# A change to a kernel

A Trainium2 kernel in raw Bass. Each change is traced through the code before it is run; then its result is given, and at the end why.

## The inputs

The reference program's inputs, by name, type and shape:

~~~text
L0_attn_hidden_states: float32 [2, 512, 256]
L0_attn_Wq: float32 [256, 256]
L0_attn_Wk: float32 [256, 256]
L0_attn_Wv: float32 [256, 256]
L0_attn_Wb: float32 [256, 16]
L0_attn_bb: float32 [16]
L0_attn_Wo: float32 [256, 256]
L0_ffn_gate_w: float32 [64, 256]
L0_ffn_w_gate: float32 [64, 96, 256]
L0_ffn_w_up: float32 [64, 96, 256]
L0_ffn_w_down: float32 [64, 256, 96]
L1_attn_Wq: float32 [256, 256]
L1_attn_bq: float32 [256]
L1_attn_Wk: float32 [256, 256]
L1_attn_bk: float32 [256]
L1_attn_Wv: float32 [256, 256]
L1_attn_bv: float32 [256]
L1_attn_Wo: float32 [256, 256]
L1_attn_bo: float32 [256]
L1_ffn_gate_w: float32 [8, 256]
L1_ffn_w1: float32 [8, 512, 256]
L1_ffn_w2: float32 [8, 256, 512]
L1_ffn_w3: float32 [8, 512, 256]
~~~

## The kernel

This version passes the check below. Parts that the changes do not touch are left out, as marked.

~~~python
from contextlib import ExitStack
import numpy as np
import concourse.bass as bass
from concourse import mybir
ALU = mybir.AluOpType
ACT = mybir.ActivationFunctionType
F32 = mybir.dt.float32
BF16 = mybir.dt.bfloat16
U32 = mybir.dt.uint32
I32 = mybir.dt.int32
AX = mybir.AxisListType
P = 128
N, D = 1024, 256
NT = N // P
KT = D // P
T = 512
H, HD = 16, 16
# ... lines 18 to 27 left out
SCALE = HD ** -0.5
EPS = 1e-5
E0, F0, K0 = 64, 96, 8
# ... lines 31 to 39 left out
def build_kernel(nc, a, out):
    with ExitStack() as ctx:
        def sb(name, shape, dt=F32):
            return ctx.enter_context(nc.sbuf_tensor(name, shape, dt))
        def sem(name):
            return ctx.enter_context(nc.semaphore(name))
        scores = ctx.enter_context(nc.psum_tensor("scores", [P, 2, 3 * 512], F32))
        misc = ctx.enter_context(nc.psum_tensor("misc", [P, 2, 512], F32))
        X = sb("X", [P, NT, D])
        xnT = sb("xnT", [P, KT, N])
# ... lines 50 to 56 left out
        identf = cf[:, 0:128]
# ... lines 58 to 60 left out
        onesf = cf[:, 1160:1161]
# ... lines 62 to 69 left out
        s_var, s_std, s_xn = sem("variance"), sem("std"), sem("xn_tile")
        s_tr, s_xnT = sem("transposed"), sem("xnT_quarter")
# ... lines 72 to 91 left out
            def link(ins):
                count[0] += 1
                ins.then_inc(s, 1)
                eng.wait_ge(s, count[0])
            return link
        def dve_norm(dve, link, n, xn, tiles=range(NT)):
            lo, hi = tiles.start, tiles.stop
            for t in tiles:
                ins = nc.vector.bn_stats(stats[:, t, :], X[:, t, :])
            link(ins)
            for t in tiles:
                ins = nc.vector.bn_aggr(mv[:, t, :], stats[:, t, :])
            ins.then_inc(s_var, 1)
            dve.wait_ge(s_std, n + 1)
            link(nc.vector.reciprocal(rstd[:, lo:hi], std[:, lo:hi]))
            for t in tiles:
                nc.vector.tensor_scalar(xn[:, t, :], X[:, t, :], mv[:, t, 0:1], rstd[:, t:t + 1],
                                        ALU.subtract, ALU.mult).then_inc(s_xn, 1)
        def act_std(act, n, tiles=range(NT)):
            lo, hi = tiles.start, tiles.stop
            act.wait_ge(s_var, n + 1)
            nc.scalar.activation(std[:, lo:hi], mv[:, lo:hi, 1], ACT.Sqrt, bias=eps[:, 0:1]).then_inc(s_std, 1)
        def pe_transposes(pe, n, src, ready, pairs=range(NT // 2)):
            for p in pairs:
                ready(p)
                if 4 * n + p - 1 > 0:
                    pe.wait_ge(s_xnT, 4 * n + p - 1)
                for k in range(KT):
                    for t in range(2):
                        c = (2 * k + t) * P
                        ins = nc.tensor.transpose(misc[:, p % 2, c:c + P],
                                                  src[:, 2 * p + t, k * P:(k + 1) * P], identf)
                ins.then_inc(s_tr, 1)
        def act_transposes(act, n, pairs=range(NT // 2)):
            for p in pairs:
                act.wait_ge(s_tr, 4 * n + p + 1)
                nc.scalar.copy(xnT[:, :, 2 * P * p:2 * P * (p + 1)],
                               misc[:, p % 2, :].rearrange("p (k n) -> p k n", k=KT)).then_inc(s_xnT, 1)
        def xn_ready(pe, l):
            return lambda p: pe.wait_ge(s_xn, NT * l + 2 * p + 2)
        with ExitStack() as att:
            def sba(name, shape, dt=F32):
                return att.enter_context(nc.sbuf_tensor(name, shape, dt))
# ... lines 135 to 222 left out
            with nc.Block() as block:
                @block.tensor
                def _(pe):
                    pe.wait_ge(s_w, 16 * 8)
                    pe_transposes(pe, 0, AO, xn_ready(pe, 0))
                    pe.wait_ge(s_xnT, 4)
                    def project(w):
                        c, (hg, b) = w % 2, unit(w // 2)
                        if w >= 3:
                            pe.wait_ge(s_rf, w)
                        for rot in range(2):
                            to = scores[:, w, rot * 512:rot * 512 + T] if w < 2 else misc[:, rot, :]
                            for k in range(KT):
                                ins = nc.tensor.matmul(to, wqk[:, 2 * c + rot, k, hg * P:(hg + 1) * P],
                                                       xnT[:, k, b * T:(b + 1) * T],
                                                       start=(k == 0), stop=(k == KT - 1))
                        ins.then_inc(s_pj, 1)
# ... lines 240 to 305 left out
                    def turn_g(u):
                        pe.wait_ge(s_ng, u + 1)
                        nc.tensor.transpose(scores[0:GH * NI, 1, 1024:1024 + P], ng[:], identf).then_inc(s_gt, 1)
# ... lines 309 to 326 left out
                    def join(u, q):
# ... lines 328 to 332 left out
                        for h in range(GH):
                            x = h * NI + it
                            if li == 1:
                                ins = nc.tensor.matmul(misc[0:64, 1, 64 * h:64 * h + 64], T1[64:128, q % 2, h, :],
                                                       XT[64:128, x, 64:128], start=True, stop=True)
                                continue
                            for lo, hi in PAIRS:
                                if lo.start == 0:
                                    nc.tensor.matmul(misc[hi, 1, 32 * h:32 * h + 32], turned[hi, :, x],
                                                     T1[hi, q % 2, h, 0:32], start=True, stop=True, skip_group_check=True,
                                                     tile_position=(hi.start, hi.start))
                                ins = nc.tensor.matmul(misc[lo, 1, 32 * h:32 * h + 32], T1[hi, q % 2, h, 0:32],
# ... lines 345 to 347 left out
                    def solve(u):
                        last = u + 1 == UNITS
                        for it in range(NI):
                            if it:
                                pe.wait_ge(s_uv, 4 * u + it)
                                for hh in range(2):
                                    for jt in range(it):
                                        for g in range(4):
                                            h = 4 * hh + g
                                            ins = nc.tensor.matmul(misc[32 * g:32 * g + 32, 0, hh * P:(hh + 1) * P],
# ... lines 358 to 364 left out
                                for hh in range(2):
                                    ins = nc.tensor.transpose(misc[:, 0, hh * P:(hh + 1) * P],
                                                              bankT[:, hh * P:(hh + 1) * P], identf)
                                ins.then_inc(s_st1, 1)
                            pe.wait_ge(s_r, 4 * u + it + 1)
                            for hh in range(2):
                                for g in range(4):
                                    h = 4 * hh + g
                                    ins = nc.tensor.matmul(misc[32 * g:32 * g + 32, 1, hh * P:(hh + 1) * P],
# ... lines 374 to 382 left out
                            for hh in range(2):
                                ins = nc.tensor.transpose(misc[:, 1, hh * P:(hh + 1) * P],
                                                          bankT[:, 256 + hh * P:256 + (hh + 1) * P], identf)
                            ins.then_inc(s_ut, 1)
                    def attend(u, hh):
                        pe.wait_ge(s_fa, use(1, u) + 4 * (hh + 1))
                        for jt in range(NI):
                            for g in range(4):
                                h, o = 4 * hh + g, OFF[jt]
                                ins = nc.tensor.matmul(misc[32 * g:32 * g + 32, hh, jt * P:T], U[:, jt, h, :],
                                                       Eu(u)[:, h, o:o + T - jt * P], start=(jt == 0),
                                                       stop=(jt == NI - 1), skip_group_check=True)
                        ins.then_inc(s_o, 1)
                    def turn_outputs(u, hh):
                        pe.wait_ge(s_oc, 2 * u + hh + 1)
                        for it in range(NI):
                            ins = nc.tensor.transpose(misc[:, hh, it * P:(it + 1) * P], bankT[:, it * P:(it + 1) * P], identf)
# ... lines 400 to 410 left out
                    project(2)
                    pe.wait_ge(s_mr, 2)
                    key_scores(0, [0, 1])
                    project(3)
                    key_scores(0, [2, 3, 4])
                    project(4)
                    key_scores(0, [5, 6, 7])
                    project(5)
                    project(6)
                    denominators(0)
                    project(7)
# ... lines 422 to 471 left out
                    pe_transposes(pe, 1, AO, lambda p: pe.wait_ge(s_ao, 2 * UNITS))
                    pe.wait_ge(s_xnT, 8)
                    pe.wait_ge(s_wol, 16)
                    for t in range(NT):
                        if t >= 2:
                            pe.wait_ge(s_xw, t - 1)
                        for k in range(KT):
                            ins = nc.tensor.matmul(misc[:, t % 2, 0:D], xnT[:, k, t * P:(t + 1) * P],
# ... lines 480 to 482 left out
                def _(dve):
# ... lines 484 to 487 left out
                    dve_norm(dve, link, 0, AO)
# ... lines 489 to 491 left out
                    def rotate_and_split(w):
                        dve.wait_ge(s_pj, w + 1)
                        a0, a1 = ropes[:, 0, :], ropes[:, 1, :]
                        straight, swapped = (scores[:, w, 0:T], scores[:, w, 512:512 + T]) if w < 2 else (misc[:, 0, :], misc[:, 1, :])
                        nc.vector.tensor_tensor(a0, straight, cosT, ALU.mult)
                        ins = nc.vector.tensor_tensor(a1, swapped, sinT, ALU.mult)
                        link(ins)
                        nc.vector.sem_inc(s_rf, 1)
                        link(nc.vector.tensor_tensor(a0, a0, a1, ALU.add))
# ... lines 501 to 510 left out
                    link(nc.vector.tensor_tensor(bcol, bcol, bb[:].unsqueeze(1).to_broadcast([P, NT, H]), ALU.add))
                    def maxima(u, m, slot):
                        c, h = m // 8, m % 8
                        dve.wait_ge(s_sa, 16 * u + m + 1)
                        nc.vector.tensor_reduce(bm[:, c, h, :],
                                                scores[:, slot, 0:WIDE].rearrange("p (a n) -> p a n", n=P),
                                                AX.X, ALU.max).then_inc(s_fd, 1)
# ... lines 518 to 520 left out
                        for it in range(NI):
                            first = ROWAT[it] // P
                            ins = nc.vector.tensor_reduce(
                                nm[:, c, :].rearrange("p (h i) -> p h i", i=NI)[:, :, it],
                                bm[:, c, :, first:first + it + 1], AX.X, ALU.max, negate=True)
# ... lines 526 to 549 left out
                    def scale(u):
# ... lines 551 to 557 left out
                        link(nc.vector.scalar_tensor_tensor(
                            out=ng[:].rearrange("p (h i) -> p h i", i=NI),
                            in0=den[:].rearrange("p (h i) -> p h i", i=NI), scalar=-1.0, in1=beta,
                            op0=ALU.mult, op1=ALU.mult))
# ... lines 562 to 569 left out
                    def invert(u):
                        link(nc.vector.tensor_tensor(
                            LB[:], LB[:], G[:].unsqueeze(1).to_broadcast([P, SB, SB]), ALU.mult))
                        Yc = Y[:].rearrange("p (c two) i -> p two c i", two=2)
                        done = {0: inverted[0], 1: inverted[0]}
                        for k in range(SB - 1):
# ... lines 576 to 578 left out
                            for x, n in parities:
# ... lines 580 to 582 left out
                                nc.vector.tensor_tensor(
                                    part, Yc[:, x, 0:n, k:k + 1].to_broadcast([P, n, w]),
                                    LB[:, k:k + 1, k + 1:SB].to_broadcast([P, n, w]), ALU.mult).then_inc(s_inv, 1)
                                inverted[0] += 1
                                products[x] = part, inverted[0]
                            for x, n in parities:
# ... lines 589 to 591 left out
                                nc.vector.tensor_tensor(below, below, part, ALU.add).then_inc(s_inv, 1)
# ... lines 593 to 599 left out
                    def scaled_sums(u, q):
# ... lines 601 to 605 left out
                        g_ = ng[:].rearrange("p (h i) -> p h i", i=NI)[:, :, it].unsqueeze(2)
                        for hi in (slice(64, 128),) if li else (PAIRS[0][1], PAIRS[1][1]):
                            ins = nc.vector.tensor_tensor(
                                T1[hi, q % 2, :, 0:n], misc[hi, 0, 0:GH * n].rearrange("p (h n) -> p h n", h=GH),
                                g_[hi].to_broadcast([hi.stop - hi.start, GH, n]), ALU.mult)
                        ins.then_inc(s_t1, 1)
                    def solved(u):
                        hg, b = unit(u)
                        for it in range(NI):
                            v = VB[:, b * NI + it, hg * P:(hg + 1) * P].rearrange("p (h d) -> p h d", d=HD)
                            g_ = ng[:].rearrange("p (h i) -> p h i", i=NI)[:, :, it].unsqueeze(2).to_broadcast([P, GH, HD])
                            r = R[:, :, 0:HD]
                            if it:
                                dve.wait_ge(s_s, 3 * u + it)
                                nc.vector.tensor_copy(bankT[:, 0:256], misc[:, 0, 0:256]).then_inc(s_sn, 1)
                                dve.wait_ge(s_st1, 3 * u + it)
                                link(nc.vector.tensor_tensor(
                                    r, misc[:, 0, 0:2 * P].rearrange("p (h d) -> p h d", d=32)[:, :, 0:HD], g_, ALU.mult))
                                nc.vector.tensor_tensor(r, r, v, ALU.add).then_inc(s_r, 1)
# ... lines 625 to 627 left out
                            nc.vector.tensor_copy(bankT[:, 256:512], misc[:, 1, 0:256]).then_inc(s_un, 1)
# ... lines 629 to 631 left out
                            nc.vector.tensor_copy(U[:, it, :, 0:HD],
                                                  misc[:, 1, 0:2 * P].rearrange("p (h d) -> p h d", d=32)[:, :, 0:HD]
                                                  ).then_inc(s_uv, 1)
                    def outputs(u):
                        hg, b = unit(u)
                        for hh in range(2):
                            dve.wait_ge(s_ot, 2 * u + hh + 1)
                            o4 = misc[:, hh, :].rearrange("p (i g d) -> p i g d", i=NI, g=4)
# ... lines 640 to 643 left out
                            nc.vector.tensor_tensor(
                                AO[:, b * NI:(b + 1) * NI, c:c + 4 * HD].rearrange("p i (g d) -> p i g d", g=4),
                                o4[:, :, :, 0:HD], rec[:].unsqueeze(3).to_broadcast([P, NI, 4, HD]),
                                ALU.mult).then_inc(s_ao, 1)
# ... lines 648 to 671 left out
                    for t in range(NT):
                        dve.wait_ge(s_wo, t + 1)
                        nc.vector.tensor_tensor(X[:, t, :], misc[:, t % 2, 0:D], X[:, t, :], ALU.add).then_inc(s_xw, 1)
                    dve.wait_ge(s_xw, NT)
                @block.scalar
                def _(act):
                    act.wait_ge(s_eps, 1)
                    act_std(act, 0)
                    act_transposes(act, 0)
                    for t in range(NT):
                        act.wait_ge(s_v, t + 1)
                        nc.scalar.copy(VB[:, t, :], misc[:, t % 2, 0:D + H]).then_inc(s_vc, 1)
                    def rows(u, c):
# ... lines 685 to 687 left out
                        nc.scalar.copy(mrow[:, c, :], scores[0:96, c, WIDE:WIDE + 64].bitcast(BF16)).then_inc(s_mr, 1)
                    def exps(u, c, h):
                        k = use(c, u) + h
                        act.wait_ge(s_sc, k + 1)
                        nc.scalar.activation(Eu(u)[:, h, :], scores[:, k % 2, 0:WIDE], ACT.Exp,
                                             scale=SCALE).then_inc(s_fa, 1)
                    def key_softmax(u):
# ... lines 695 to 699 left out
                        for s in range(2):
                            for it in range(NI):
                                to, of = diagonal_block(u, s, it)
                                nc.scalar.copy(to, of).then_inc(s_ga, 1)
                        act.wait_ge(s_den, u + 1)
                        nc.scalar.copy(bankD[:], scores[:, 1, 0:512]).then_inc(s_dc, 1)
                    def fill_XT(u, s):
                        rows = slice(SB * s, SB * (s + 1))
                        nc.scalar.copy(XT[rows, :, rows], turned[rows].rearrange("p i e -> p e i")).then_inc(s_xt, 1)
                    def joined(u, q):
# ... lines 710 to 713 left out
                        if li == 1:
                            ins = nc.scalar.copy(xt[0:64, :, 64:128],
                                                 misc[0:64, 1, :].rearrange("p (h n) -> p h n", h=GH))
                        else:
                            nc.scalar.copy(xr[32:64, :, 0:32],
                                           misc[32:64, 1, 0:256].rearrange("p (h n) -> p h n", h=GH))
                            for lo, hi in PAIRS:
                                ins = nc.scalar.copy(xt[lo, :, hi],
                                                     misc[lo, 1, 0:256].rearrange("p (h n) -> p h n", h=GH))
                        ins.then_inc(s_lv, 1)
                    def copy_outputs(u, hh):
# ... lines 725 to 727 left out
                        nc.scalar.copy(bankT[:], misc[:, hh, :]).then_inc(s_oc, 1)
# ... lines 729 to 760 left out
                    act_transposes(act, 1)
                @block.gpsimd
                def _(pool):
# ... lines 764 to 771 left out
                    pool.wait_ge(s_xn, NT)
# ... lines 773 to 795 left out
                def _(sp):
                    sp.dma_start(X[:], a["x"].rearrange("(t p) d -> p t d", p=P)).then_inc(s_x, 16)
# ... lines 798 to 843 left out
                    sp.dma_start(X[:], a["x"].rearrange("(t p) d -> p t d", p=P)).then_inc(s_x, 16)
        w13 = sb("w13", [P, E1, KT, 2 * F1])
        w2 = sb("w2", [P, E1, FT, D])
        w1 = sb("w_lin", [P, 4, KT, D])
        bias = sb("bias_lin", [P, 3, KT])
        bo = sb("bo", [P, D])
        s_lw = sem("lin_weights")
        ig = sb("gather_slots", [P, NT, K0], U32)
        w8 = sb("w8", [P, NT, K0])
        NG = 16
        s_gb = [sem(f"gathered{j}") for j in range(NG)]
        s_acc0 = sem("row_added")
        with ExitStack() as moe:
            def sbm(name, shape, dt=F32):
                return moe.enter_context(nc.sbuf_tensor(name, shape, dt))
            xn = sbm("xn_moe", [P, NT, D])
# ... lines 860 to 869 left out
            m8 = sbm("m8", [P, NT, K0])
            V8g = sbm("V8g", [P, NT, K0])
            V8s = sbm("V8s", [P, NT, K0])
            isc = sbm("scatter_slots", [P, NT, K0], U32)
# ... lines 874 to 877 left out
            sg = xn[:, 0:2].rearrange("p t d -> p (t d)")[:, 0:4 * F0].rearrange("p (j t f) -> p j t f", j=2, t=2)
            hid = xn[:, 2:4].rearrange("p t d -> p (t d)")[:, 0:4 * F0].rearrange("p (j t f) -> p j t f", j=2, t=2)
# ... lines 880 to 896 left out
            with nc.Block() as block:
                @block.tensor
                def _(pe):
                    pe_transposes(pe, 2, xn, xn_ready(pe, 1))
                    pe.wait_ge(s_xnT, 12)
                    pe.wait_ge(s_gw, 16)
                    for t in range(NT):
                        for k in range(KT):
                            ins = nc.tensor.matmul(scores[:, 0, t * E0:(t + 1) * E0], xnT[:, k, t * P:(t + 1) * P],
# ... lines 906 to 914 left out
                    def turn(j, i):
                        pe.wait_ge(s_lx[j], (i + 1) * 16)
                        for k in range(KT):
                            for t in range(2):
                                c = (2 * k + t) * P
                                ins = nc.tensor.transpose(misc[:, j % 2, c:c + P], xg[:, j, t, k * P:(k + 1) * P], identf)
                        ins.then_inc(s_t, 1)
# ... lines 922 to 928 left out
                    def turn_hidden(j, e):
                        pe.wait_ge(s_h, e + 1)
                        for t in range(2):
                            ins = nc.tensor.transpose(scores[0:F0, j % 2, 512 + t * P:512 + (t + 1) * P],
                                                      hid[:, j % 2, t, :], identf)
# ... lines 934 to 943 left out
                    def body(i, first, last):
                        for j in range(NB):
                            e = NB * i + j
                            if not (last and j == NB - 1):
                                turn((j + 1) % NB, i + (j + 1) // NB)
# ... lines 949 to 956 left out
                    turn(0, 0)
# ... lines 958 to 962 left out
                def _(dve):
                    link = chain(dve, s_dv2)
                    dve_norm(dve, link, 1, xn)
# ... lines 966 to 968 left out
                    link(nc.vector.tensor_reduce(mx[:], lg, AX.X, ALU.max))
                    nc.vector.tensor_tensor(pr[:], lg, mx[:].unsqueeze(2).to_broadcast(bc), ALU.subtract).then_inc(s_sub, 1)
                    dve.wait_ge(s_ex, 1)
                    link(nc.vector.tensor_reduce(mx[:], pr[:], AX.X, ALU.add))
                    link(nc.vector.reciprocal(mx[:], mx[:]))
                    link(nc.vector.tensor_tensor(pr[:], pr[:], mx[:].unsqueeze(2).to_broadcast(bc), ALU.mult))
# ... lines 975 to 984 left out
                    link(nc.vector.tensor_scalar(slot[:], rk, float(CAP), -1.0, ALU.min, ALU.add))
                    link(nc.vector.tensor_scalar(val[:], rk, float(CAP), None, ALU.is_le))
                    link(nc.vector.tensor_tensor(slot[:], slot[:], base0.unsqueeze(1).to_broadcast(bc), ALU.add))
                    link(nc.vector.tensor_scalar(slot[:], slot[:], -1.0, BIG, ALU.mult, ALU.add))
                    link(nc.vector.tensor_tensor(Vg[:], slot[:], selb[:], ALU.mult))
                    link(nc.vector.tensor_tensor(Vs[:], Vg[:], val[:], ALU.mult))
# ... lines 991 to 994 left out
                    nc.vector.tensor_scalar(isc[:], V8s[:], -1.0, BIG, ALU.mult, ALU.add).then_inc(s_idx, 1)
                    nc.vector.tensor_scalar(ig[:], V8g[:], -1.0, BIG, ALU.mult, ALU.add).then_inc(s_idx, 1)
                    link(nc.vector.tensor_tensor(pr[:], pr[:], val[:], ALU.mult))
                    for g in range(NT * K0):
                        t, k = g // K0, g % K0
                        if g >= 2:
                            dve.wait_ge(s_pk, g - 1)
                        nc.vector.scalar_tensor_tensor(
                            out=pick[:, g % 2, :], in0=Vg[:, t, :], scalar=V8g[:, t, k:k + 1], in1=pr[:, t, :],
                            op0=ALU.is_equal, op1=ALU.mult, accum_out=w8[:, t, k:k + 1]).then_inc(s_pk, 1)
                    dve.wait_ge(s_pk, NT * K0)
# ... lines 1006 to 1012 left out
                    def body(i, first, last):
                        for j in range(NB):
# ... lines 1015 to 1017 left out
                            nc.vector.tensor_tensor(hid[:, j % 2], sg[:, j % 2], up, ALU.mult).then_inc(s_h, 1)
# ... lines 1019 to 1027 left out
                def _(act):
                    act_std(act, 1)
                    act_transposes(act, 2)
                    act.wait_ge(s_sub, 1)
                    nc.scalar.activation(pr[:], pr[:], ACT.Exp).then_inc(s_ex, 1)
                    for i, name in enumerate(("wk1", "wv1", "wq1", "wo1")):
                        act.dma_start(w1[:, i], a[name].rearrange("(k p) n -> p k n", p=P)).then_inc(s_lw, 16)
                    for i, name in enumerate(("bk1", "bv1", "bq1")):
                        act.dma_start(bias[:, i, :], a[name].rearrange("(k p) -> p k", p=P),
                                     allow_slow_non_contiguous=True).then_inc(s_lw, 16)
                    act.dma_start(bo[:], a["bo1"].partition_broadcast(P)).then_inc(s_lw, 16)
# ... lines 1039 to 1041 left out
                    def copy_hidden(j, e):
                        act.wait_ge(s_th0, e + 1)
                        nc.scalar.copy(hT[:, j % 2, :], scores[0:F0, j % 2, 512:512 + CAP]).then_inc(s_hc0, 1)
                    def copy_rows(j, e):
                        act.wait_ge(s_t, e + 1)
                        nc.scalar.copy(xgT[:, j % 2].rearrange("p k n -> p (k n)"), misc[:, j % 2, :]).then_inc(s_xt0, 1)
# ... lines 1048 to 1061 left out
                def _(pool):
                    pool.wait_ge(s_idx, 2)
                    pool.wait_ge(s_zf, 16 * NZ)
                    for t in range(NT):
                        for k in range(K0):
                            pool.indirect_dma_start(
                                out=xbuf, out_offset=bass.IndirectOffsetOnAxis(ap=isc[:, t, k:k + 1], axis=0),
                                in_=xn[:, t, :], in_offset=None, bounds_check=E0 * CAP - 1,
                                oob_is_err=False).then_inc(s_sc0, 16)
                @block.sync
                def _(sp):
# ... lines 1073 to 1083 left out
                    sp.wait_ge(s_sc0, 16 * NT * K0)
# ... lines 1085 to 1097 left out
                                load_weights((j // GE + NW - 2) % NW, NW * i + j // GE + NW - 2)
                            if not (first and j < 2):
                                store((j - 2) % NB, e - 2)
                    steps(sp.Fori, E0 // NB, body)
                    store(NB - 2, E0 - 2)
                    store(NB - 1, E0 - 1)
                    for j in range(NY):
                        sp.wait_ge(s_st[j], 16 * (E0 // NY))
        gb = sb("gb", [P, NG, D])
        with ExitStack() as lin:
# ... lines 1108 to 1117 stand in the diff
                sem("lin_projected"), sem("lin_low"), sem("lin_phi"), sem("lin_context"),
                sem("lin_out"), sem("lin_added"), sem("lin_chain"))
            with nc.Block() as block:
                @block.gpsimd
                def _(pool):
                    for g in range(NT * K0):
                        t, k = g // K0, g % K0
                        if g >= NG:
                            pool.wait_ge(s_acc0, g - NG + 1)
                        pool.indirect_dma_start(
                            out=gb[:, g % NG, :], out_offset=None, in_=ybuf,
                            in_offset=bass.IndirectOffsetOnAxis(ap=ig[:, t, k:k + 1], axis=0),
                            bounds_check=E0 * CAP - 1, oob_is_err=True).then_inc(s_gb[g % NG], 16)
# ... lines 1131 to 1224 stand in the diff
                return ffn.enter_context(nc.sbuf_tensor(name, shape, dt))
            xn = sbf("xn_ffn", [P, NT, D])
            gate1 = sbf("gate1", [P, KT, E1])
            bc = [P, NT, E1]
            pr = sbf("probs1", bc)
            mx = sbf("mx1", [P, NT])
            m8 = sbf("m81", bc)
            i8 = sbf("i81", bc, U32)
            f8 = sbf("f81", bc)
# ... lines 1234 to 1255 left out
            gb = sbf("gb1", [P, K1 * NT, D])
# ... lines 1257 to 1264 left out
            assert K1 * NT == NG
# ... lines 1266 to 1275 left out
            with nc.Block() as block:
                @block.sync
                def _(sp):
# ... lines 1279 to 1294 left out
                        body(t, t % 2)
                    with sp.Fori(2, TL // 2 - 1) as i:
                        body(2 * i, 0)
                        body(2 * i + 1, 1)
                    for t in range(TL - 3, TL):
                        body(t, t % 2)
                    store(TL - 1, (TL - 1) % 2)
                    sp.wait_ge(s_acc, NT * K1)
                    sp.dma_start(out.rearrange("(t p) d -> p t d", p=P), X[:]).then_inc(s_out, 16)
# ... lines 1304 to 1311 stand in the diff
                            ins = nc.tensor.matmul(misc[:, 0, t * E1:(t + 1) * E1], xnT[:, k, t * P:(t + 1) * P],
                                                   gate1[:, k, :], start=(k == 0), stop=(k == KT - 1))
                    ins.then_inc(s_lg, 1)
                    pe.wait_ge(s_sel, 1)
                    for q in range(NT):
                        nc.tensor.matmul(scores[:, 0, T:T + E1], onesb, selb[:, q, :], start=(q == 0), stop=(q == NT - 1))
                    for t in range(NT):
                        for q in range(t + 1):
                            ins = nc.tensor.matmul(scores[:, 0, t * E1:(t + 1) * E1], triu if q == t else onesb,
# ... lines 1321 to 1325 left out
                    def turn_x(t, j):
# ... lines 1327 to 1332 left out
                        for k in range(KT):
                            ins = nc.tensor.transpose(misc[:, 1, k * P:(k + 1) * P], xg[:, j, k * P:(k + 1) * P], identf)
                        ins.then_inc(s_xt, 1)
                    def project(t, j, e, g, s):
                        for k in range(KT):
                            ins = nc.tensor.matmul(scores[:, j, g * F1:(g + 1) * F1], xgT[:, j, k, :],
                                                   w13[:, bass.ds(e, 1), k, g * F1:(g + 1) * F1].rearrange("p e n -> p (e n)"),
                                                   start=(k == 0), stop=(k == KT - 1))
                        ins.then_inc(s, 1)
                    def turn_h(t, j):
# ... lines 1343 to 1345 left out
                        for f in range(FT):
                            ins = nc.tensor.transpose(scores[:, j, 2 * F1 + f * P:2 * F1 + (f + 1) * P],
                                                      hid[:, j, f * P:(f + 1) * P], identf)
                        ins.then_inc(s_th, 1)
                    def down(t, j, e):
# ... lines 1351 to 1353 left out
                        for f in range(FT):
                            ins = nc.tensor.matmul(misc[:, 0, 0:D], hT[:, j, f * P:(f + 1) * P],
# ... lines 1356 to 1360 left out
                    def body(t, j):
# ... lines 1362 to 1367 left out
                        project(t, j, e, 0, s_g)
                        if not (isinstance(t, int) and t == 0):
                            turn_h(t - 1, 1 - j)
                        project(t, j, e, 1, s_u)
                        if not (isinstance(t, int) and t == 0):
                            down(t - 1, 1 - j, expert(t - 1))
                    turn_x(0, 0)
                    pairs_of_tiles(pe.Fori, body)
                    turn_h(TL - 1, (TL - 1) % 2)
# ... lines 1377 to 1384 stand in the diff
                        act.wait_ge(s_xt, t + 1)
                        if not (isinstance(t, int) and t < 2):
                            act.wait_ge(s_u, t - 1)
                        nc.scalar.copy(xgT[:, j].rearrange("p k n -> p (k n)"), misc[:, 1, 0:KT * P]).then_inc(s_xc, 1)
                    def body(t, j):
                        if not (isinstance(t, int) and t + 1 == TL):
                            copy_x(t + 1, 1 - j)
                        act.wait_ge(s_g, t + 1)
                        if not (isinstance(t, int) and t < 2):
                            act.wait_ge(s_h, t - 1)
                        nc.scalar.activation(sg[:, j, :], scores[:, j, 0:F1], ACT.Silu).then_inc(s_sl, 1)
                    copy_x(0, 0)
                    pairs_of_tiles(act.Fori, body)
# ... lines 1398 to 1404 stand in the diff
                    nc.vector.tensor_tensor(pr[:], lg, mx[:].unsqueeze(2).to_broadcast(bc), ALU.subtract).then_inc(s_sub, 1)
                    dve.wait_ge(s_ex, 1)
                    link(nc.vector.tensor_reduce(mx[:], pr[:], AX.X, ALU.add))
                    link(nc.vector.reciprocal(mx[:], mx[:]))
                    link(nc.vector.tensor_tensor(pr[:], pr[:], mx[:].unsqueeze(2).to_broadcast(bc), ALU.mult))
                    for t in range(NT):
                        ins = nc.vector.max(m8[:, t, :], pr[:, t, :])
                    link(ins)
                    for t in range(NT):
# ... lines 1414 to 1416 left out
                    for k in range(K1):
                        ins = nc.vector.tensor_tensor(one[:, k], iota8.unsqueeze(1).to_broadcast(bc),
                                                      f8[:, :, k].unsqueeze(2).to_broadcast(bc), ALU.is_equal)
                    link(ins)
                    nc.vector.tensor_tensor(selb[:], one[:, 0], one[:, 1], ALU.add).then_inc(s_sel, 1)
                    link(nc.vector.tensor_tensor(den2[:], m8[:, :, 0], m8[:, :, 1], ALU.add))
                    link(nc.vector.reciprocal(den2[:], den2[:]))
                    link(nc.vector.tensor_tensor(wt[:], m8[:, :, 0:K1], den2[:].unsqueeze(2).to_broadcast([P, NT, K1]), ALU.mult))
# ... lines 1425 to 1427 left out
                    link(nc.vector.tensor_scalar(cnt[:], scores[:, 0, T:T + E1], float(CAP // P), None, ALU.mult))
                    link(nc.vector.tensor_tensor(over[:], cnt[:].unsqueeze(2).to_broadcast(sq),
                                                 steps_of.unsqueeze(1).to_broadcast(sq), ALU.is_gt))
                    link(nc.vector.tensor_reduce(tiles[:], over[:], AX.X, ALU.add))
                    link(nc.vector.tensor_tensor_scan(ends[:], onesf.to_broadcast([P, E1]), tiles[:], 0.0, ALU.mult, ALU.add))
                    link(nc.vector.tensor_tensor(first_slot[:], ends[:], tiles[:], ALU.subtract))
                    link(nc.vector.tensor_scalar(first_slot[:], first_slot[:], float(P), -1.0, ALU.mult, ALU.add))
                    rk = scores[:, 0, 0:NT * E1].rearrange("p (t e) -> p t e", e=E1)
                    link(nc.vector.tensor_tensor(pos[:], rk, first_slot[:].unsqueeze(1).to_broadcast(bc), ALU.add))
                    for k in range(K1):
                        ins = nc.vector.tensor_tensor(at_k[:, k], pos[:], one[:, k], ALU.mult)
                    link(ins)
                    link(nc.vector.tensor_reduce(slot_f[:], at_k[:], AX.X, ALU.add))
                    nc.vector.tensor_copy(slots[:], slot_f[:]).then_inc(s_sl1, 1)
                    link(nc.vector.tensor_scalar(cnt[:], ends[:], float(CAP), None, ALU.mult))
                    tq = [1, TL, E1]
                    link(nc.vector.tensor_tensor(past[:], base0[0:1, 0:TL].unsqueeze(2).to_broadcast(tq),
                                                 cnt[0:1, :].unsqueeze(1).to_broadcast(tq), ALU.is_ge))
                    link(nc.vector.tensor_reduce(owner_f[:], past[:], AX.X, ALU.add))
# ... lines 1447 to 1450 left out
                    def copy_y(t, j):
# ... lines 1452 to 1454 left out
                        nc.vector.tensor_copy(yb[:, j, :], misc[:, 0, 0:D]).then_inc(s_yc, 1)
                    def body(t, j):
# ... lines 1457 to 1460 left out
                        nc.vector.tensor_tensor(hid[:, j, :], sg[:, j, :], scores[:, j, F1:2 * F1], ALU.mult).then_inc(s_h, 1)
# ... lines 1462 to 1466 left out
                    for k in range(K1):
                        for t in range(NT):
                            dve.wait_ge(s_gb[k * NT + t], 16 * (NT * K0 // NG + 1))
                            if k:
                                dve.wait_ge(s_acc, t + 1)
                            nc.vector.scalar_tensor_tensor(out=X[:, t, :], in0=gb[:, k * NT + t, :], scalar=wt[:, t, k:k + 1],
                                                           in1=X[:, t, :], op0=ALU.mult, op1=ALU.add).then_inc(s_acc, 1)
                @block.gpsimd
                def _(pool):
                    pool.wait_ge(s_sl1, 1)
                    pool.wait_ge(s_zf1, 16 * NZ1)
                    for k in range(K1):
                        for t in range(NT):
                            pool.indirect_dma_start(
                                out=xs, out_offset=bass.IndirectOffsetOnAxis(ap=slots[:, k, t:t + 1], axis=0),
                                in_=xn[:, t, :], in_offset=None, bounds_check=TL * P - 1,
# ... lines 1483 to 1485 left out
                    for k in range(K1):
                        for t in range(NT):
                            pool.indirect_dma_start(
                                out=gb[:, k * NT + t, :], out_offset=None, in_=ys,
                                in_offset=bass.IndirectOffsetOnAxis(ap=slots[:, k, t:t + 1], axis=0),
                                bounds_check=TL * P - 1, oob_is_err=True).then_inc(s_gb[k * NT + t], 16)
def shape_constants():
    r = np.arange(P)
    half = HD // 2
    inv = (np.float32(1.0) / np.power(np.float32(10000.0), np.arange(half, dtype=np.float32) / np.float32(half))).astype(np.float32)
    ang = (np.arange(T, dtype=np.float32)[:, None] * inv[None, :]).astype(np.float32)
    cos, sin = np.cos(ang).astype(np.float32), np.sin(ang).astype(np.float32)
    d = r % HD
    C = cos[:, d % half].T
    S = np.where(d[:, None] < half, -1.0, 1.0) * sin[:, d % half].T
# ... lines 1501 to 1507 left out
    first = strict.copy()
# ... lines 1509 to 1511 left out
def kernel(**inputs):
# ... lines 1513 to 1518 left out
    data = {
# ... lines 1520 to 1522 left out
        "bb": g["L0_attn_bb"], "gate0": g["L0_ffn_gate_w"].T,
# ... lines 1524 to 1526 left out
        "wk1": g["L1_attn_Wk"].T, "wv1": g["L1_attn_Wv"].T, "wq1": g["L1_attn_Wq"].T, "wo1": g["L1_attn_Wo"].T,
        "bk1": g["L1_attn_bk"], "bv1": g["L1_attn_bv"], "bq1": g["L1_attn_bq"], "bo1": g["L1_attn_bo"],
        "gate1": g["L1_ffn_gate_w"].T,
# ... lines 1530 to 1542 left out
    return r.results[0]["out_0"].reshape(2, T, D)
~~~

## The check

Each version is built for the chip and then run in the instruction-level simulator with its race detector on. The run must end, and the outputs must be finite and agree with the reference within bounds. A version can fail by a data race, a semaphore race, a deadlock, NaN or inf, wrong values, a read of memory that it has not written, or a refusal by the build. The simulator fills memory that was never written with NaN and refuses most reads of bytes that still belong to an earlier tile.

## Change 1, to the kernel above

~~~diff
--- before.py
+++ after.py
@@ -1108,10 +1108,10 @@
             def sbl(name, shape, dt=F32):
                 return lin.enter_context(nc.sbuf_tensor(name, shape, dt))
             xn = sbl("xn_lin", [P, NT, D])
-            low = sbl("low", [P, 2, 2, T])
-            relu = sbl("relu", [P, 2, 2, T])
-            kv = sbl("kv", [P, 2, T])
-            cum = sbl("cum", [P, 2, T])
+            low = sbl("low", [P, 2, 2, D])
+            relu = sbl("relu", [P, 2, 2, D])
+            kv = sbl("kv", [P, 2, KT, P])
+            cum = sbl("cum", [P, 2, KT, P])
             ctxT = sbl("ctxT", [P, KT, N])
             s_re = sem("lin_relu")
             s_pr, s_lo, s_ph, s_cx, s_oo, s_xl, s_kvr = (
@@ -1131,94 +1131,114 @@
                 @block.tensor
                 def _(pe):
                     pe.wait_ge(s_lw, 16 * 8)
-                    for half in range(2):
-                        pe_transposes(pe, 3, xn, xn_ready(pe, 2), range(2 * half, 2 * half + 2))
-                        pe.wait_ge(s_xnT, 14 + 2 * half)
-                        for mt in range(KT):
-                            w = 2 * half + mt
-                            if w >= 2:
-                                pe.wait_ge(s_cx, w - 1)
-                            for c in range(3):
+                    def turn(t):
+                        pe.wait_ge(s_xn, NT * 2 + t + 1)
+                        if t:
+                            pe.wait_ge(s_xnT, 12 + t)
+                        for k in range(KT):
+                            ins = nc.tensor.transpose(misc[:, 0, k * P:(k + 1) * P], xn[:, t, k * P:(k + 1) * P], identf)
+                        ins.then_inc(s_tr, 1)
+                    def project(t):
+                        pe.wait_ge(s_xnT, 12 + t + 1)
+                        if t >= 2:
+                            pe.wait_ge(s_cx, t - 1)
+                        for c in (2, 0, 1):
+                            for mt in range(KT):
+                                b = (c * KT + mt) * P
                                 for k in range(KT):
-                                    ins = nc.tensor.matmul(scores[:, w % 2, c * T:(c + 1) * T],
-                                                           w1[:, c, k, mt * P:(mt + 1) * P],
-                                                           xnT[:, k, half * T:(half + 1) * T],
-                                                           start=(k == 0), stop=(k == KT - 1))
-                            ins.then_inc(s_pr, 1)
-                    for half in range(2):
-                        pe.wait_ge(s_cx, 2 * half + 2)
-                        for t in range(HT * half, HT * (half + 1)):
-                            if t >= 2:
-                                pe.wait_ge(s_xl, t - 1)
-                            for k in range(KT):
-                                ins = nc.tensor.matmul(misc[:, t % 2, 0:D], ctxT[:, k, t * P:(t + 1) * P], w1[:, 3, k, :],
-                                                       start=(k == 0), stop=(k == KT - 1))
-                            ins.then_inc(s_oo, 1)
+                                    ins = nc.tensor.matmul(scores[:, t % 2, b:b + P], w1[:, c, k, mt * P:(mt + 1) * P],
+                                                           xnT[:, k, t * P:(t + 1) * P], start=(k == 0), stop=(k == KT - 1))
+                        ins.then_inc(s_pr, 1)
+                    def out(t):
+                        pe.wait_ge(s_cx, t + 1)
+                        if t:
+                            pe.wait_ge(s_xl, t)
+                        for k in range(KT):
+                            ins = nc.tensor.matmul(misc[:, 1, 0:D], ctxT[:, k, t * P:(t + 1) * P], w1[:, 3, k, :],
+                                                   start=(k == 0), stop=(k == KT - 1))
+                        ins.then_inc(s_oo, 1)
+                    for t in range(NT):
+                        turn(t)
+                        project(t)
+                        out(t)
                 @block.scalar
                 def _(act):
-                    for half in range(2):
-                        act_std(act, 2 + half, range(HT * half, HT * (half + 1)))
-                        act_transposes(act, 3, range(2 * half, 2 * half + 2))
-                        for mt in range(KT):
-                            w, r = 2 * half + mt, mt
-                            act.wait_ge(s_pr, w + 1)
-                            for x, c in ((0, 0), (1, 2)):
-                                ins = nc.scalar.activation(relu[:, r, x, :], scores[:, r, c * T:(c + 1) * T], ACT.Relu,
-                                                           bias=bias[:, c, mt:mt + 1])
-                            ins.then_inc(s_re, 1)
-                            act.wait_ge(s_lo, w + 1)
-                            nc.scalar.activation(low[:, r], low[:, r], ACT.Exp).then_inc(s_ph, 1)
+                    for t in range(NT):
+                        r = t % 2
+                        act_std(act, 2 + t, range(t, t + 1))
+                        act.wait_ge(s_tr, 12 + t + 1)
+                        nc.scalar.copy(xnT[:, :, t * P:(t + 1) * P],
+                                       misc[:, 0, 0:KT * P].rearrange("p (k n) -> p k n", k=KT)).then_inc(s_xnT, 1)
+                        act.wait_ge(s_lo, t + 1)
+                        nc.scalar.activation(low[:, r], low[:, r], ACT.Exp).then_inc(s_ph, 1)
                 @block.vector
                 def _(dve):
                     link = chain(dve, s_kvr)
-                    def gathered(t):
-                        for k in range(K0):
-                            g = t * K0 + k
-                            dve.wait_ge(s_gb[g % NG], 16 * (g // NG + 1))
-                            if k:
-                                dve.wait_ge(s_acc0, g)
-                            nc.vector.scalar_tensor_tensor(out=X[:, t, :], in0=gb[:, g % NG, :], scalar=w8[:, t, k:k + 1],
-                                                           in1=X[:, t, :], op0=ALU.mult, op1=ALU.add).then_inc(s_acc0, 1)
-                    def window(half, mt):
-                        w, r = 2 * half + mt, mt
-                        dve.wait_ge(s_re, w + 1)
+                    def add_gathered(g):
+                        t, k = g // K0, g % K0
+                        dve.wait_ge(s_gb[g % NG], 16 * (g // NG + 1))
+                        if k:
+                            dve.wait_ge(s_acc0, g)
+                        nc.vector.scalar_tensor_tensor(out=X[:, t, :], in0=gb[:, g % NG, :], scalar=w8[:, t, k:k + 1],
+                                                       in1=X[:, t, :], op0=ALU.mult, op1=ALU.add).then_inc(s_acc0, 1)
+                    def of_tile(t):
+                        return range(t * K0, (t + 1) * K0)
+                    def lowered(t):
+                        r = t % 2
+                        dve.wait_ge(s_pr, t + 1)
                         for x, c in ((0, 0), (1, 2)):
-                            ins = nc.vector.tensor_scalar(low[:, r, x, :], scores[:, r, c * T:(c + 1) * T],
-                                                          bias[:, c, mt:mt + 1], 0.0, ALU.add, ALU.min)
+                            for mt in range(KT):
+                                b = (c * KT + mt) * P
+                                ins = nc.vector.tensor_scalar(low[:, r, x, mt * P:(mt + 1) * P], scores[:, r, b:b + P],
+                                                              bias[:, c, mt:mt + 1], 0.0, ALU.add, ALU.min)
                         ins.then_inc(s_lo, 1)
-                        dve.wait_ge(s_ph, w + 1)
+                        for x, c in ((0, 0), (1, 2)):
+                            for mt in range(KT):
+                                b = (c * KT + mt) * P
+                                ins = nc.vector.tensor_scalar(relu[:, r, x, mt * P:(mt + 1) * P], scores[:, r, b:b + P],
+                                                              bias[:, c, mt:mt + 1], 0.0, ALU.add, ALU.max)
+                        ins.then_inc(s_re, 1)
+                    def context(t):
+                        r = t % 2
+                        dve.wait_ge(s_re, t + 1)
+                        dve.wait_ge(s_ph, t + 1)
                         link(nc.vector.tensor_tensor(relu[:, r], relu[:, r], low[:, r], ALU.add))
-                        link(nc.vector.scalar_tensor_tensor(out=kv[:, r, :], in0=scores[:, r, T:2 * T],
-                                                            scalar=bias[:, 1, mt:mt + 1], in1=relu[:, r, 0, :],
-                                                            op0=ALU.add, op1=ALU.mult))
-                        link(nc.vector.tensor_tensor_scan(cum[:, r, :], onesf.to_broadcast([P, T]), kv[:, r, :],
-                                                          0.0, ALU.mult, ALU.add))
-                        nc.vector.scalar_tensor_tensor(out=ctxT[:, mt, half * T:(half + 1) * T], in0=cum[:, r, :],
-                                                       scalar=SCALE, in1=relu[:, r, 1, :], op0=ALU.mult,
-                                                       op1=ALU.mult).then_inc(s_cx, 1)
-                    def add_outputs(half):
-                        x = X[:, HT * half:HT * (half + 1), :]
-                        link(nc.vector.tensor_tensor(x, x, bo[:].unsqueeze(1).to_broadcast([P, HT, D]), ALU.add))
-                        for t in range(HT * half, HT * (half + 1)):
-                            dve.wait_ge(s_oo, t + 1)
-                            nc.vector.tensor_tensor(X[:, t, :], misc[:, t % 2, 0:D], X[:, t, :], ALU.add).then_inc(s_xl, 1)
-                    for t in range(HT):
-                        gathered(t)
-                    dve.wait_ge(s_acc0, HT * K0)
+                        for mt in range(KT):
+                            b = (KT + mt) * P
+                            ins = nc.vector.scalar_tensor_tensor(out=kv[:, r, mt, :], in0=scores[:, r, b:b + P],
+                                                                 scalar=bias[:, 1, mt:mt + 1],
+                                                                 in1=relu[:, r, 0, mt * P:(mt + 1) * P],
+                                                                 op0=ALU.add, op1=ALU.mult)
+                        link(ins)
+                        for mt in range(KT):
+                            ins = nc.vector.tensor_tensor_scan(cum[:, r, mt, :], onesf.to_broadcast([P, P]), kv[:, r, mt, :],
+                                                               cum[:, 1 - r, mt, P - 1:P] if t % HT else 0.0,
+                                                               ALU.mult, ALU.add)
+                        link(ins)
+                        nc.vector.scalar_tensor_tensor(out=ctxT[:, :, t * P:(t + 1) * P], in0=cum[:, r],
+                                                       scalar=SCALE, in1=relu[:, r, 1, :].rearrange("p (m n) -> p m n", m=KT),
+                                                       op0=ALU.mult, op1=ALU.mult).then_inc(s_cx, 1)
+                    def add_output(t):
+                        dve.wait_ge(s_oo, t + 1)
+                        nc.vector.tensor_tensor(X[:, t, :], misc[:, 1, 0:D], X[:, t, :], ALU.add).then_inc(s_xl, 1)
+                    for g in of_tile(0):
+                        add_gathered(g)
                     dve.wait_ge(s_lw, 16 * 8)
-                    dve_norm(dve, link, 2, xn, range(HT))
-                    gathered(HT)
-                    gathered(HT + 1)
-                    window(0, 0)
-                    gathered(HT + 2)
-                    window(0, 1)
-                    gathered(HT + 3)
-                    dve.wait_ge(s_acc0, NT * K0)
-                    dve_norm(dve, link, 3, xn, range(HT, NT))
-                    window(1, 0)
-                    window(1, 1)
-                    add_outputs(0)
-                    add_outputs(1)
+                    for t in range(NT):
+                        dve.wait_ge(s_acc0, (t + 1) * K0)
+                        dve_norm(dve, link, 2 + t, xn, range(t, t + 1))
+                        dve.wait_ge(s_xn, NT * 2 + t + 1)
+                        link(nc.vector.tensor_tensor(X[:, t, :], X[:, t, :], bo[:], ALU.add))
+                        ahead = of_tile(t + 1) if t + 1 < NT else ()
+                        for g in ahead[:2]:
+                            add_gathered(g)
+                        lowered(t)
+                        for g in ahead[2:-3]:
+                            add_gathered(g)
+                        context(t)
+                        for g in ahead[-3:]:
+                            add_gathered(g)
+                        add_output(t)
                     dve.wait_ge(s_xl, NT)
         with ExitStack() as ffn:
             def sbf(name, shape, dt=F32):
@@ -1304,8 +1324,8 @@
                     sp.wait_ge(s_out, 16)
                 @block.tensor
                 def _(pe):
-                    pe_transposes(pe, 4, xn, xn_ready(pe, 3))
-                    pe.wait_ge(s_xnT, 20)
+                    pe_transposes(pe, 5, xn, xn_ready(pe, 3))
+                    pe.wait_ge(s_xnT, 24)
                     pe.wait_ge(s_gw, 16)
                     for t in range(NT):
                         for k in range(KT):
@@ -1377,8 +1397,8 @@
                     down(TL - 1, (TL - 1) % 2, expert(TL - 1))
                 @block.scalar
                 def _(act):
-                    act_std(act, 4)
-                    act_transposes(act, 4)
+                    act_std(act, 10)
+                    act_transposes(act, 5)
                     act.wait_ge(s_sub, 1)
                     nc.scalar.activation(pr[:], pr[:], ACT.Exp).then_inc(s_ex, 1)
                     def copy_x(t, j):
@@ -1398,7 +1418,7 @@
                 @block.vector
                 def _(dve):
                     link = chain(dve, s_lnk)
-                    dve_norm(dve, link, 4, xn)
+                    dve_norm(dve, link, 10, xn)
                     dve.wait_ge(s_lg, 1)
                     lg = misc[:, 0, 0:NT * E1].rearrange("p (t e) -> p t e", e=E1)
                     link(nc.vector.tensor_reduce(mx[:], lg, AX.X, ALU.max))
~~~

### Trace

1. Hunks in order.
- Hunk 1 (allocations): `low`, `relu` go from [P,2,2,512] to [P,2,2,256]; `kv`, `cum` become [P,2,KT,128].
- Hunk 2, PE: halves become tiles t=0..7. `turn` writes `misc[:, 0]`, `project` writes `scores[:, t % 2]`, `out` writes `misc[:, 1]`; semaphores s_xn, s_xnT, s_tr, s_pr, s_cx, s_xl, s_oo.
- Hunk 2, ScalarE: per tile a std, a copy into xnT and an Exp; the Relu leaves this engine.
- Hunk 2, VectorE: gathers split 2/3/3 around `lowered` and `context`; the scan is carried between tiles; the `bo` add moves early.
- Hunks 3 to 5: indices in the ffn block become 5, 24 and 10.

2. Space and layout. Per partition, `low` and `relu` fall from 8192 to 4096 bytes each, `kv` and `cum` from 4096 to 2048 each. Nothing grows. In `scores`, b = (c*2+mt)*128 peaks at 640, so columns 0..767 of 1536 are used: c=0 and c=1 in the first bank of the slot, c=2 in the second. Every 128-column output stays within one bank.

3. Do the accumulation groups damage each other? c=0 and c=1 share a bank, and the Trainium skill's PSUM page says a starting matmul clears the written bits of the whole bank. The k loop is innermost, so each group has stopped before the next starts, and bits rather than data are cleared. The finished sums stay intact.

4. Are the transposes counted correctly? Calls n=0,1,2 give s_tr = s_xnT = 12. For t=0, PE waits s_xn >= 17, transposes, and s_tr becomes 13. ScalarE waits `12 + t + 1` = 13 and copies, s_xnT 13; `project(0)` waits 13. For t=3: turn waits s_xnT 15, s_tr 16, copy, s_xnT 16, project waits 16. For t=7 both end at 20. In the ffn, n=5 waits s_tr 21..24, and PE waits s_xnT 24. These agree.

5. Norm counts. dve_norm 0 and 1 leave s_var = s_std = 2 and s_xn = 16. Tile t uses n=2+t: ScalarE waits s_var 3+t, VectorE waits s_std 3+t. After t=7 both are 10 and s_xn is 24. In the ffn, n=10 waits 11, and `xn_ready(pe, 3)` waits 26..32. This matches the eight ffn increments.

6. Can the three engines lock? At t=0, VectorE adds gathers 0..7, passes `s_acc0` 8 and issues bn_aggr; ScalarE answers with s_std 3; xn gives s_xn 17; PE turns; ScalarE copies; PE projects and s_pr is 1. VectorE adds gathers 8 and 9, then `lowered(0)` raises s_lo 1; ScalarE Exp raises s_ph 1; `context(0)` raises s_cx 1; PE `out(0)` raises s_oo 1; `add_output(0)` raises s_xl 1. PE reaches turn(1) only after out(0), and VectorE reaches norm 1 only after add_output(0), which needs out(0) alone. At t=4, out(4) waits s_cx 5 and s_xl 4, the latter from add_output(3). At t=7 `ahead` is `()`, all three slices are empty, and s_xl ends at 8. The chain always advances.

7. Gathers. For t+1=1: `ahead[:2]` is 8,9, `ahead[2:-3]` is 10,11,12, `ahead[-3:]` is 13,14,15; every g occurs once and in order. g=9 waits s_acc0 9. Pool's g=16 waits s_acc0 1, met by g=0; g=63 waits 48. VectorE g=16 waits `s_gb[0]` at 32. The next norm waits `(t + 1) * K0`, 16 for tile 1. No slot is overwritten while read, and no two gathers in flight share a semaphore.

8. Is a `scores` slot overwritten too early? project(2) writes slot 0 after `s_cx` >= 1. Its readers are lowered(0), both series, and kv in context(0). context waits s_re 1, which covers the relu reads; kv is linked before the s_cx instruction. All are behind the wait. ScalarE no longer reads `scores`.

9. Could PSUM engines meet in one bank? PE writes `misc[:, 0]` for t+1 only after `s_xnT` 12+t+1, after the copy of t. `misc[:, 1]` is rewritten after `s_xl` >= t. While VectorE reads `scores[:, r]`, PE is stopped at `pe.wait_ge(s_cx, t + 1)` in `out`. No overlap appears.

10. SBUF reuse inside VectorE. `lowered(2)` writes relu[:, 0], which the last instruction of context(0) reads without a link after it. Is that ordered? lowered(2) waits s_pr 3, and PE posted that only after `s_cx` >= 1, which that instruction raised on completion. The same path covers cum[:, 0] being rewritten by scan 2. kv[:, 0] was read by scan 0, which is linked. low[:, 0] was last written by Exp 0 and read by the linked add. ScalarE's Exp of tile 2 waits s_lo 3 and touches only `low`, while the relu series writes `relu`.

11. Carried scan. At t=1, r=1, the initial value is `cum[:, 0, mt, 127:128]`, written by scan 0 and linked, so the stale [P,1] operand hazard that the VectorE page warns of is closed by that wait. At t=4 the start is 0.0, the second sequence; HT itself is in unseen lines, but its use as `HT * half` beside NT halves makes it 4. At t=7 cum[:, 0] holds tile 6. cum[:, 1-r] is never unwritten when read. A [P,1] fp32 pointer scalar in SBUF is a form the Trainium skill names for tensor_tensor_scan, and all operands start at partition 0.

12. Arithmetic. c=0,1,2 are wk1, wv1, wq1 with biases bk1, bv1, bq1. phi = max(x+b,0) + exp(min(x+b,0)) matches the former Relu on ScalarE. The tensor_scalar mixes a pointer and an immediate, each legal. relu[:, r, 1] viewed as (m n) matches the columns mt*P. ctxT is written [P,2,128] and out(t) reads the same columns after s_cx t+1.

13. `bo` add. X[:, t] is read by the norm, then `dve.wait_ge(s_xn, NT * 2 + t + 1)` stands before the add, so the normed input has no bias. The add is linked before add_output. `bo` arrived through `s_lw` 128, eight loads. The sum is the same as before, bias added once.

14. Removed and shadowed names. The ScalarE increments of s_re are gone; VectorE now raises s_re once per tile and waits t+1. `def out(t)` is local to the PE function, so the later `out.rearrange` on the sync engine still sees the kernel's output.

15. Weighing: no fault was met. The riskiest new access is the scan's read of `cum[:, 1 - r, mt, P - 1:P]`, closed by `link(ins)` after the previous tile's scans; next is the rewrite of `relu[:, r]`, closed through PE's `pe.wait_ge(s_cx, t - 1)`. The residual risk is the builder's acceptance of the scan's initial operand. The forecast is a pass.

Verdict before the run: it passes the check (chance of passing: 90 in 100).

### Result

The version passed the check. It also gave the right result on a Trainium2 chip.

## Why change 1 passed

A near version failed with a data race:

~~~text
PsumBankConflict: PSUM bank conflict (core 0): Activation READ(scores) and the earlier DVE READ(scores) both use PSUM bank 0, partitions 0-31, and nothing orders them: the earlier instruction is DVE instruction #1216 and engine Activation is only synchronized with DVE instructions through #1211.
[cut]
~~~

From that version to this one:

~~~diff
--- before.py
+++ after.py
@@ -1170,13 +1170,4 @@
                         nc.scalar.copy(xnT[:, :, t * P:(t + 1) * P],
                                        misc[:, 0, 0:KT * P].rearrange("p (k n) -> p k n", k=KT)).then_inc(s_xnT, 1)
-                        act.wait_ge(s_pr, t + 1)
-                        if t >= 2:
-                            act.wait_ge(s_cx, t - 1)
-                        for x, c in ((0, 0), (1, 2)):
-                            for mt in range(KT):
-                                b = (c * KT + mt) * P
-                                ins = nc.scalar.activation(relu[:, r, x, mt * P:(mt + 1) * P], scores[:, r, b:b + P], ACT.Relu,
-                                                           bias=bias[:, c, mt:mt + 1])
-                        ins.then_inc(s_re, 1)
                         act.wait_ge(s_lo, t + 1)
                         nc.scalar.activation(low[:, r], low[:, r], ACT.Exp).then_inc(s_ph, 1)
@@ -1202,4 +1193,10 @@
                                                               bias[:, c, mt:mt + 1], 0.0, ALU.add, ALU.min)
                         ins.then_inc(s_lo, 1)
+                        for x, c in ((0, 0), (1, 2)):
+                            for mt in range(KT):
+                                b = (c * KT + mt) * P
+                                ins = nc.vector.tensor_scalar(relu[:, r, x, mt * P:(mt + 1) * P], scores[:, r, b:b + P],
+                                                              bias[:, c, mt:mt + 1], 0.0, ALU.add, ALU.max)
+                        ins.then_inc(s_re, 1)
                     def context(t):
                         r = t % 2
~~~

The easiest place to break is the reading of `scores[:, t % 2]` after `project(t)`. The rule comes from the message and, in agreement, from the Trainium skill's PSUM page: two engines may not use one bank and quadrant at the same time, read against read included.

In the near version ScalarE waited `act.wait_ge(s_pr, t + 1)` and read `scores[:, r, b:b + P]` for the Relu. VectorE's `lowered(t)` started on the same semaphore and read the same columns. Nothing ordered the two, hence Activation READ against DVE READ in bank 0. The DVE side, #1216, is likely one of the `low` reads, since the message names no line.

This version keeps both series on VectorE: the max series, `0.0, ALU.add, ALU.max)`, follows the min series on one engine, and ScalarE's Exp reads only `low`. The kernel before the change also read `scores` from both engines, but there `dve.wait_ge(s_re, w + 1)` held VectorE until the Relu reads were done.

PE stays out as well: after `project(t)` it stops at `pe.wait_ge(s_cx, t + 1)` in `out(t)`, and that increment comes after the linked kv reads. By the skill page the near version's overlap can raise `PSUM_COLLISION` and return wrong data on the chip. That is not run.

The trace in hindsight. The forecast was right. Steps 8 and 9 decided it: "ScalarE no longer reads `scores`", and PE is held at `pe.wait_ge(s_cx, t + 1)`. They reach the bank the near version's message names, though the trace did not spell out that two reads can collide. The result settles step 15's doubt: the build accepts the `cum[:, 1 - r, mt, P - 1:P]` initial operand, and the chip gave the right result with it. Step 11's value HT = 4 was inferred, because its definition is left out; the correct output agrees with it.

To carry over. When a change splits the readers of one PSUM result between ScalarE and VectorE, or lets both start on the producer's semaphore, check that a wait orders even two reads of the same bank and quadrant, or that one engine does all the reads.
